# A change to a kernel

A Trainium2 kernel in Tile for eight cores. Each change is traced through the code before it is run; then its result is given, and at the end why.

## The inputs

From the reference program:

~~~python
kernel_name = 'mk_xattn_ffn_d1_seqx_r2_380688'
~~~

The reference program's inputs, by name, type and shape, before any split over the cores:

~~~text
x: bfloat16 [8, 512, 1024]
ctx_512: bfloat16 [8, 512, 256]
L0_ffn_select_weight: bfloat16 [8, 1024, 8]
L0_ffn_select_mean_diff: bfloat16 [8, 1024]
L0_ffn_imp_center: bfloat16 [8]
L0_ffn_imp_slope: bfloat16 [8]
L0_ffn_lora_update: bfloat16 [8, 1024, 8]
L0_ffn_lora_degen: bfloat16 [8, 1024, 8]
L0_ffn_bias_w: bfloat16 [8, 1024]
L0_ffn_debias_w: bfloat16 [8, 1024]
~~~

## The kernel

This version passes the check below.

~~~python
from contextlib import ExitStack
import concourse.bass as bass
from concourse import mybir
from concourse.kernels.custom_comms.operand import get_peer_info
from concourse.libnrt import ArmIdentity
BF = mybir.dt.bfloat16
F32 = mybir.dt.float32
ALU = mybir.AluOpType
ACTF = mybir.ActivationFunctionType
AX = mybir.AxisListType
ET = mybir.EngineType
E = 1024
EPS = 1e-5
SCALE = 1.0 / (32.0 ** 0.5)
KMAX2 = (75.0 / (32.0 * SCALE)) ** 2
NCH = 4
def input_shard_spec():
    s = (("core_a", "core_b", "hbm"), None, None)
    return {"x": s, "ctx_512": s}
def chip(arm):
    base = int(arm) - int(arm) % 8
    by_rank = {a.logical % 8: a.pa for a in (ArmIdentity(base + j, n=512) for j in range(8))}
    return [by_rank[r] for r in range(8)]
def kernel(tc, ins, outs):
    nc = tc.nc
    x, ctx = ins["x"], ins["ctx_512"]
    out = outs[0]
    st = ExitStack()
    const = st.enter_context(tc.sbuf_pool(name="const", bufs=1))
    work = st.enter_context(tc.sbuf_pool(name="work", bufs=3))
    fx = st.enter_context(tc.sbuf_pool(name="fx", bufs=2))
    ptp = st.enter_context(tc.sbuf_pool(name="ptp", bufs=5))
    ps_s = st.enter_context(tc.psum_pool(name="ps_s", bufs=2))
    ps_o = st.enter_context(tc.psum_pool(name="ps_o", bufs=1))
    ps_m = st.enter_context(tc.psum_pool(name="ps_m", bufs=1))
    x_all = const.tile([128, 4, E], BF, name="x_all")
    x_sb = [x_all[:, i, :] for i in range(4)]
    c_sb = const.tile([128, 4, 256], BF, name="c_sb")
    nc.sync.dma_start(out=x_sb[0][:, 0:512], in_=x[0, 0:128, 0:512])
    nc.scalar.dma_start(out=c_sb[:], in_=ctx[0].rearrange("(p c) e -> p c e", p=128))
    nc.sync.dma_start(out=x_sb[0][:, 512:1024], in_=x[0, 0:128, 512:1024])
    for qc in range(1, 4):
        nc.sync.dma_start(out=x_sb[qc], in_=x[0, qc * 128:(qc + 1) * 128, :])
    w_raw = const.tile([128, 8, 4, 16], BF, name="w_raw")
    u_raw = const.tile([128, 8, 4, 16], BF, name="u_raw")
    g_raw = const.tile([128, 8, 4, 16], BF, name="g_raw")
    mdb = const.tile([24, E], BF, name="mdb")
    dgT = const.tile([73, E], BF, name="dgT")
    mdn = const.tile([24, E], BF, name="mdn")
    nc.sync.dma_start(out=mdn[0:8, :], in_=ins["L0_ffn_select_mean_diff"][:, :])
    nc.sync.dma_start(out=mdn[8:16, :], in_=ins["L0_ffn_debias_w"][:, :])
    nc.sync.dma_start(out=mdn[16:24, :], in_=ins["L0_ffn_bias_w"][:, :])
    for t_, nm in ((w_raw, "L0_ffn_select_weight"), (u_raw, "L0_ffn_lora_update"), (g_raw, "L0_ffn_lora_degen")):
        for v in range(4):
            for g in range(2):
                nc.sync.dma_start(
                    out=t_[32 * v:32 * v + 32].rearrange("p n (h g) r -> p (n h) g r", h=2)[:, :, g],
                    in_=ins[nm].ap().rearrange("n (h v g p b) s -> v g p (n h) (b s)", h=2, v=4, g=2, p=32, b=2)[v, g])
    cen_b = const.tile([128, 8], BF, name="cen_b")
    slp_b = const.tile([128, 8], BF, name="slp_b")
    nc.scalar.dma_start(out=cen_b[:], in_=ins["L0_ffn_imp_center"].ap().rearrange("(o n) -> o n", o=1).broadcast_to([128, 8]))
    nc.scalar.dma_start(out=slp_b[:], in_=ins["L0_ffn_imp_slope"].ap().rearrange("(o n) -> o n", o=1).broadcast_to([128, 8]))
    ident = const.tile([128, 128], BF, name="ident")
    nc.gpsimd.memset(ident[:], 1.0)
    nc.gpsimd.affine_select(out=ident[:], in_=ident[:], compare_op=ALU.is_equal, fill=0.0, base=0,
                            pattern=[[-1, 128]], channel_multiplier=1)
    zed = const.tile([128, 512], BF, name="zed")
    nc.vector.memset(zed[:], 0.0)
    kT = const.tile([128, 2, 4, 128], BF, name="kT")
    v_sb = const.tile([128, 4, 8, 33], BF, name="v_sb")
    nc.gpsimd.memset(v_sb[:], 1.0)
    qT = [const.tile([128, 8, 128], BF, name=f"qT{i}") for i in range(4)]
    mhalf = const.tile([128, 1], F32, name="mhalf")
    nc.gpsimd.memset(mhalf[:], -0.5)
    def rstd(ve):
        rs = work.tile([128, 1], F32, tag="rs", name="rs")
        nc.gpsimd.tensor_tensor(out=rs[:], in0=ve[:], in1=mhalf[:], op=ALU.pow)
        return rs
    def prep_q(c):
        stt = work.tile([128, 2, 6], F32, tag="bst", name="bst")
        for hf in range(2):
            nc.vector.bn_stats(out=stt[:, hf, :], in_=x_sb[c][:, hf * 512:(hf + 1) * 512])
            if c and not hf:
                yield
        mv = work.tile([128, 2], F32, tag="mv", name="mv")
        nc.vector.bn_aggr(out=mv[:], in_=stt[:])
        ve = work.tile([128, 1], F32, tag="ve", name="ve")
        nc.vector.tensor_scalar_add(ve[:], mv[:, 1:2], EPS)
        rs = rstd(ve)
        yield
        q = [None, None]
        def norm(half):
            q[half] = work.tile([128, 4, 4, 32], BF, tag=f"q{half}", name="q")
            nc.vector.tensor_scalar(
                out=q[half][:].rearrange("p g v d -> p v g d"),
                in0=x_sb[c][:, half * 512:(half + 1) * 512].rearrange("p (v g d) -> p v g d", v=4, g=4),
                scalar1=mv[:, 0:1], scalar2=rs[:, 0:1], op0=ALU.subtract, op1=ALU.mult)
        def trans(half):
            pq = ps_m.tile([128, 4, 128], BF, tag="m", name="pq")
            for g in range(4):
                nc.tensor.transpose(pq[:, g, :], q[half][:, g].rearrange("p v d -> p (v d)"), ident[:])
            nc.vector.tensor_copy(qT[c][:, half * 4:half * 4 + 4, :], pq[:])
        norm(0)
        if c == 0:
            yield
        norm(1)
        yield
        if c == 1:
            pq = ps_m.tile([128, 8, 128], BF, tag="m", name="pq")
            for g in range(8):
                nc.tensor.transpose(pq[:, g, :], q[g // 4][:, g % 4].rearrange("p v d -> p (v d)"), ident[:])
            nc.vector.tensor_copy(qT[c][:], pq[:])
            yield
            return
        trans(0)
        yield
        trans(1)
        yield
    pk = [ps_s.tile([128, 4, 128], BF, tag="s", name=f"pk{i}") for i in range(2)]
    spot = ps_o.tile([128, 512], F32, tag="o", name="spot")
    def warm(k):
        for _ in range(k):
            nc.tensor.matmul(spot[:, 0:256], lhsT=zed[:, 0:128], rhs=zed[:, 0:256], start=True, stop=True)
    def prep_k(half):
        for t in range(4):
            nc.tensor.transpose(pk[half][:, t, :], c_sb[:, t, half * 128:(half + 1) * 128], ident[:])
    def copy_k(half, copy):
        copy(kT[:, half], pk[half][:])
    blk4 = const.tile([128, 4], BF, name="blk4")
    ones1 = const.tile([128, 1], BF, name="ones1")
    nc.vector.memset(ones1[:], 1.0)
    ksq = [const.tile([128, 4, 128], BF, name=f"ksq{i}") for i in range(2)]
    unsafe = const.tile([1, 1], mybir.dt.int32, name="unsafe")
    def k_norms():
        nrm = ps_s.tile([128, 2, 4, 4], F32, tag="s", name="nrm")
        for half in range(2):
            for t in range(4):
                nc.tensor.matmul(nrm[:, half, t, :], lhsT=ksq[half][:, t, :], rhs=blk4[:], start=True, stop=True)
        big = work.tile([128, 32], BF, tag="big", name="big")
        nc.vector.tensor_scalar(out=big[:], in0=nrm[:].rearrange("p a b c -> p (a b c)"), scalar1=KMAX2, scalar2=None,
                                op0=ALU.is_gt)
        yield
        cnt = ps_s.tile([1, 32], F32, tag="s", name="cnt")
        nc.tensor.matmul(cnt[:], lhsT=ones1[:], rhs=big[:], start=True, stop=True)
        nc.vector.tensor_reduce(out=unsafe[:], in_=cnt[:], axis=AX.X, op=ALU.max)
        yield
    def exact_attention():
        with tc.For_i(0, 4) as c:
            def xs(c0, w):
                return x_all[:, bass.ds(c, 1), bass.ds(c0, w)].rearrange("p o f -> p (o f)")
            stt = fx.tile([128, 2, 6], F32, tag="bst", name="bst")
            for hf in range(2):
                nc.vector.bn_stats(out=stt[:, hf, :], in_=xs(hf * 512, 512))
            mv = fx.tile([128, 2], F32, tag="mv", name="mv")
            nc.vector.bn_aggr(out=mv[:], in_=stt[:])
            ve = fx.tile([128, 1], F32, tag="ve", name="ve")
            nc.vector.tensor_scalar_add(ve[:], mv[:, 1:2], EPS)
            rs = fx.tile([128, 1], F32, tag="rs", name="rs")
            nc.gpsimd.tensor_tensor(out=rs[:], in0=ve[:], in1=mhalf[:], op=ALU.pow)
            qx = fx.tile([128, 2, 4, 128], BF, tag="qx", name="qx")
            for half in range(2):
                q = fx.tile([128, 4, 4, 32], BF, tag="q", name="q")
                nc.vector.tensor_scalar(
                    out=q[:].rearrange("p g v d -> p v g d"),
                    in0=xs(half * 512, 512).rearrange("p (v g d) -> p v g d", v=4, g=4),
                    scalar1=mv[:, 0:1], scalar2=rs[:, 0:1], op0=ALU.subtract, op1=ALU.mult)
                pq = ps_m.tile([128, 4, 128], BF, tag="m", name="pq")
                for g in range(4):
                    nc.tensor.transpose(pq[:, g, :], q[:, g].rearrange("p v d -> p (v d)"), ident[:])
                nc.vector.tensor_copy(qx[:, half], pq[:])
            with tc.For_i(0, 2) as half:
                ks = fx.tile([128, 512], BF, tag="ks", name="ks")
                nc.vector.tensor_copy(ks[:], kT[:, bass.ds(half, 1)].rearrange("p o c k -> p (o c k)"))
                vs = fx.tile([128, 4, 4, 33], BF, tag="vs", name="vs")
                nc.vector.tensor_copy(vs[:], v_sb[:, :, bass.ds(half * 4, 4), :])
                with tc.For_i(0, 4) as g:
                    qs = fx.tile([128, 128], BF, tag="qs", name="qs")
                    nc.vector.tensor_copy(qs[:], qx[:, bass.ds(half, 1), bass.ds(g, 1)].rearrange("p a b k -> p (a b k)"))
                    for kvl in range(4):
                        b = kvl * 32
                        sx = ps_s.tile([128, 512], F32, tag="s", name="sx")
                        nc.tensor.matmul(sx[:], lhsT=qs[b:b + 32, :], rhs=ks[b:b + 32, :],
                                         start=True, stop=True, tile_position=(b, 0))
                        nm = fx.tile([128, 1], F32, tag="nm", name="nm")
                        nc.vector.tensor_reduce(out=nm[:], in_=sx[:], axis=AX.X, op=ALU.max)
                        nc.vector.tensor_scalar(out=nm[:], in0=nm[:], scalar1=-SCALE, scalar2=None, op0=ALU.mult)
                        px = fx.tile([128, 4, 128], BF, tag="px", name="px")
                        nc.scalar.activation(out=px[:].rearrange("p c k -> p (c k)"), in_=sx[:], func=ACTF.Exp,
                                             scale=SCALE, bias=nm[:, 0:1])
                        pp = ps_m.tile([128, 4, 128], BF, tag="m", name="pp")
                        for t in range(4):
                            nc.tensor.transpose(pp[:, t, :], px[:, t, :], ident[:])
                        pxT = fx.tile([128, 4, 128], BF, tag="pxT", name="pxT")
                        nc.vector.tensor_copy(pxT[:], pp[:])
                        ox = ps_o.tile([128, 33], F32, tag="o", name="ox")
                        for t in range(4):
                            nc.tensor.matmul(ox[:], lhsT=pxT[:, t, :],
                                             rhs=vs[:, t, kvl, :],
                                             start=(t == 0), stop=(t == 3))
                        rx = fx.tile([128, 1], F32, tag="rx", name="rx")
                        nc.vector.reciprocal(rx[:], ox[:, 32:33])
                        xc = xs(half * 512 + g * 32 + kvl * 128, 32)
                        nc.vector.scalar_tensor_tensor(out=xc, in0=ox[:, 0:32], scalar=rx[:, 0:1], in1=xc,
                                                       op0=ALU.mult, op1=ALU.add)
        nc.vector.memset(kT[:], 0.0)
        nc.vector.memset(v_sb[:, :, :, 0:32], 0.0)
    wall = const.tile([128, 8, 8, 17], BF, name="wall")
    cmb = const.tile([128, 8, 17], F32, name="cmb")
    mean1 = const.tile([128, 128], BF, name="mean1")
    nc.gpsimd.memset(mean1[:], 1.0 / E)
    cen_s = const.tile([128, 8], F32, name="cen_s")
    FEAT = dict(h=2, v=4, g=2, p=32, b=2)
    def prep_ffn():
        nc.gpsimd.memset(dgT[64:73, :], 1.0)
        nc.gpsimd.tensor_tensor(out=cen_s[:], in0=cen_b[:], in1=slp_b[:], op=ALU.mult)
        nc.gpsimd.tensor_copy(wall[:, :, :, 0:8].rearrange("p k n s -> p n k s"),
                              w_raw[:].rearrange("p n j (b s) -> p n (j b) s", b=2))
        for hf in range(2):
            nc.vector.tensor_copy(mdb[:, hf * 512:hf * 512 + 512].rearrange("n (g v e) -> n v g e", g=2, v=4),
                                  mdn[:, hf * 512:hf * 512 + 512].rearrange("n (v g e) -> n v g e", g=2, v=4))
        yield
        pm = ps_m.tile([128, 8, 24], BF, tag="m", name="pm")
        mv_ = mdb[:].rearrange("n (j p b) -> n j b p", j=4, b=2)
        for kb in range(8):
            nc.tensor.transpose(pm[:, kb, :], mv_[:, kb // 2, kb % 2], ident[0:24, 0:24])
        mdT = const.tile([128, 8, 24], BF, name="mdT")
        nc.vector.tensor_copy(mdT[:], pm[:])
        yield
        nc.gpsimd.tensor_scalar(out=wall[:, :, :, 8], in0=mdT[:, :, 0:8], scalar1=-2.0, scalar2=None, op0=ALU.mult)
        nc.gpsimd.tensor_copy(wall[:, :, :, 9:17].rearrange("p k n s -> p n k s"),
                              u_raw[:].rearrange("p n j (b s) -> p n (j b) s", b=2))
        msk = const.tile([16, 8, 17], F32, name="msk")
        nc.gpsimd.memset(msk[:], -1.0)
        nc.gpsimd.memset(msk[:, :, 8:9], -0.5)
        nc.gpsimd.affine_select(out=msk[:, :, 0:9], in_=msk[:, :, 0:9], compare_op=ALU.is_equal, fill=0.0, base=0,
                                pattern=[[-1, 8], [0, 9]], channel_multiplier=1)
        nc.gpsimd.affine_select(out=msk[:, :, 9:17], in_=msk[:, :, 9:17], compare_op=ALU.is_equal, fill=0.0, base=-8,
                                pattern=[[-1, 8], [0, 8]], channel_multiplier=1)
        ones16 = const.tile([16, 128], F32, name="ones16")
        nc.gpsimd.memset(ones16[:], 1.0)
        yield
        gal = const.tile([128, 8, 8, 9], BF, name="gal")
        nc.gpsimd.tensor_copy(gal[:, :, :, 0:8].rearrange("p k n h -> p n k h"),
                              g_raw[:].rearrange("p n j (b h) -> p n (j b) h", b=2))
        nc.gpsimd.tensor_copy(gal[:, :, :, 8], mdT[:, :, 16:24])
        yield
        wk = [const.tile([128, 4 >> i, 136], F32 if i < 2 else BF, name=f"wk{i}") for i in range(3)]
        wv8 = wall[:].rearrange("p k n s -> p k (n s)")
        for i in range(3):
            a, m = (wv8, 4) if i == 0 else (wk[i - 1], 4 >> i)
            nc.gpsimd.tensor_tensor(out=wk[i][:], in0=a[:, 0:m], in1=a[:, m:2 * m], op=ALU.add)
        pc = ps_m.tile([16, 8, 17], F32, tag="m", name="pc")
        for kb in range(8):
            nc.tensor.matmul(pc[:].rearrange("p n s -> p (n s)"), lhsT=mdT[:, kb, 0:16],
                             rhs=wall[:, kb].rearrange("p n s -> p (n s)"), start=(kb == 0), stop=(kb == 7))
            if kb == 3:
                yield
        cm = const.tile([16, 8, 17], F32, name="cm")
        nc.vector.tensor_tensor(out=cm[:], in0=pc[:], in1=msk[:], op=ALU.mult)
        yield
        dv_ = dgT[0:72, :].rearrange("r (h v g p b) -> r h g b v p", **FEAT)
        def degen(hf):
            pd = ps_m.tile([72, 4, 128], BF, tag="m", name="pd")
            for kk in range(4):
                nc.tensor.transpose(pd[:, kk, :], gal[:, hf * 4 + kk].rearrange("p n h -> p (n h)"), ident[:])
            for g in range(2):
                nc.vector.tensor_copy(dv_[:, hf, g], pd[:, g * 2:g * 2 + 2].rearrange("r b (v p) -> r b v p", v=4))
        degen(0)
        yield
        degen(1)
        yield
        pcs = ps_m.tile([128, 136], F32, tag="m", name="pcs")
        nc.tensor.matmul(pcs[:], lhsT=mean1[:], rhs=wk[2][:, 0], start=True, stop=True)
        wm = const.tile([128, 136], BF, name="wm")
        nc.vector.tensor_copy(wm[:], pcs[:])
        for hf in range(2):
            wv = wall[:, hf * 4:hf * 4 + 4].rearrange("p k n s -> p k (n s)")
            nc.gpsimd.tensor_tensor(out=wv, in0=wv, in1=wm[:].unsqueeze(1).broadcast_to([128, 4, 136]),
                                    op=ALU.subtract)
        yield
        pb = ps_m.tile([128, 136], F32, tag="m", name="pb")
        nc.tensor.matmul(pb[:], lhsT=ones16[:], rhs=cm[:].rearrange("p n s -> p (n s)"), start=True, stop=True)
        nc.vector.tensor_copy(cmb[:].rearrange("p n s -> p (n s)"), pb[:])
        yield
    prio = const.tile([128, 8], F32, name="prio")
    nc.gpsimd.iota(prio[:], pattern=[[-1, 8]], base=8, channel_multiplier=0, allow_small_or_imprecise_dtypes=True)
    prn = [const.tile([128, 8, 18], F32, name=f"prn{ci}") for ci in range(NCH)]
    for ci in range(NCH):
        nc.vector.memset(prn[ci][:, :, 17:18], 1.0)
    x2 = [const.tile([128, E], BF, name=f"x2_{ci}") for ci in range(NCH)]
    xT = [const.tile([128, 8, 128], BF, name=f"xT{ci}") for ci in range(NCH)]
    PIECES = [[(0, E)], [(0, E)], [(0, 512), (512, 512)], [(c0, 256) for c0 in range(0, E, 256)]]
    SEM0 = [0, 1, 2, 4]
    gat = [[const.tile([128, 8, w], BF, name=f"gat{ci}_{c0}") for c0, w in PIECES[ci]] for ci in range(NCH)]
    bst2 = [const.tile([128, 4, 6], F32, name=f"bst2_{ci}") for ci in range(NCH)]
    class Round:
        def __init__(self, ci, half, gp, left):
            self.ci, self.half, self.gp, self.left, self.po = ci, half, gp, left, None
            self.closing = half == 1 and gp == 1
    def heads():
        for ci in range(NCH):
            for half in range(2):
                for gp in range(2):
                    r = Round(ci, half, gp, 8)
                    for gi in range(2):
                        for kvl in range(4):
                            yield ci, r, half, gp * 2 + gi, kvl
    def qk_exp(hs):
        sc = ps_s.tile([128, 3, 4, 128], F32, tag="s", name="sc")
        nc.tensor.matmul(sc[:, 0].rearrange("p t k -> p (t k)"), lhsT=zed[:, 0:128], rhs=zed[:], start=True, stop=True)
        for t in range(4):
            for i, (ci, r, half, g, kvl) in enumerate(hs):
                b = kvl * 32
                nc.tensor.matmul(sc[:, i, t], lhsT=kT[b:b + 32, half, t, :],
                                 rhs=qT[ci][b:b + 32, half * 4 + g], start=True, stop=True, tile_position=(b, 0))
        pt = ptp.tile([128, 3, 4, 128], BF, tag="pt", name="pt")
        n = len(hs)
        nc.scalar.activation(out=pt[:, 0:n].rearrange("p a b c -> p (a b c)"),
                             in_=sc[:, 0:n].rearrange("p a b c -> p (a b c)"), func=ACTF.Exp, scale=SCALE)
        while pre:
            pre.pop(0)()
        return pt
    def fv(r):
        j = r.half * 2 + r.gp
        return x2[r.ci][:, j * 256:j * 256 + 256]
    def natural(ap, c0, w):
        v0, h0 = c0 % 512 // 128, c0 // 512
        return ap.rearrange("p (h g v e) -> p h v g e", h=2, g=2, v=4)[:, h0, v0:v0 + w // 128]
    def pv(hd, pt):
        ci, r, half, g, kvl = hd
        if r.po is None:
            r.po = ps_o.tile([128, 8, 33], F32, tag="o", name="po")
        for t in range(4):
            nc.tensor.matmul(r.po[:, kvl * 2 + g % 2, :], lhsT=pt[:, t, :],
                             rhs=v_sb[:, t, half * 4 + kvl, :], start=(t == 0), stop=(t == 3))
        r.left -= 1
        if r.left:
            return
        rc = work.tile([128, 8], F32, tag="rc", name="rc")
        nc.vector.reciprocal(rc[:], r.po[:, :, 32])
        on = work.tile([128, 8, 32], F32, tag="on", name="on")
        nc.vector.tensor_tensor(out=on[:], in0=r.po[:, :, 0:32],
                                in1=rc[:].unsqueeze(2).broadcast_to([128, 8, 32]), op=ALU.mult)
        eng = nc.vector if r.closing else nc.gpsimd
        eng.tensor_tensor(out=fv(r).rearrange("p (k e) -> p k e", k=4),
                          in0=x_sb[ci][:, half * 512:half * 512 + 512].rearrange("p (k g e) -> p k g e", k=4, g=2)[:, :, r.gp],
                          in1=on[:].rearrange("p (k g) d -> p k (g d)", g=2), op=ALU.add)
    def stats(r):
        nc.vector.bn_stats(out=bst2[r.ci][:, r.half * 2 + r.gp, :], in_=fv(r))
    def turn(*rr):
        n = 2 * len(rr)
        ptr = pst([128, n, 128], BF, "ptr")
        for i in range(n):
            xv = fv(rr[i // 2]).rearrange("t (p b) -> t b p", b=2)
            nc.tensor.transpose(ptr[:, i, :], xv[:, i % 2], ident[:])
        j = (rr[0].half * 2 + rr[0].gp) * 2
        if tail[0]:
            yield
        nc.vector.tensor_copy(xT[rr[0].ci][:, j:j + n], ptr[:])
        yield
    tail = [False]
    spare = [False]
    pre = []
    turns = [0]
    def pst(shape, dt, name):
        turns[0] += spare[0]
        if turns[0] % 3:
            return ps_s.tile(shape, dt, tag="s", name=name)
        return ps_m.tile(shape, dt, tag="m", name=name)
    def ffn(ci, cc):
        mv = work.tile([128, 2], F32, tag="mv2", name="mv2")
        nc.vector.bn_aggr(out=mv[:], in_=bst2[ci][:])
        ve = work.tile([128, 1], F32, tag="ve2", name="ve2")
        nc.vector.tensor_scalar_add(ve[:], mv[:, 1:2], EPS)
        rs = rstd(ve)
        if tail[0]:
            yield
        sm = work.tile([128, 3], F32, tag="sm", name="sm")
        nc.gpsimd.tensor_scalar(out=sm[:, 0:1], in0=rs[:], scalar1=-1.0, scalar2=None, op0=ALU.mult)
        nc.gpsimd.tensor_scalar(out=sm[:, 1:2], in0=rs[:], scalar1=1.0, scalar2=None, op0=ALU.add)
        nc.gpsimd.tensor_tensor(out=sm[:, 2:3], in0=rs[:], in1=mv[:, 0:1], op=ALU.mult)
        hh = work.tile([128, 1], F32, tag="hh", name="hh")
        nc.vector.reciprocal(hh[:], ve[:])
        nc.vector.tensor_scalar(out=hh[:], in0=hh[:], scalar1=-E * EPS, scalar2=float(E), op0=ALU.mult, op1=ALU.add)
        yield
        pr = pst([128, 8, 17], F32, "pr")
        for kb in range(8):
            nc.tensor.matmul(pr[:].rearrange("p n s -> p (n s)"), lhsT=xT[ci][:, kb],
                             rhs=wall[:, kb].rearrange("p n s -> p (n s)"), start=(kb == 0), stop=(kb == 7))
            if kb == 3 and not tail[0]:
                yield
        df = work.tile([128, 8, 8], F32, tag="df", name="df")
        den = work.tile([128, 8], F32, tag="den", name="den")
        num = work.tile([128, 8], F32, tag="num", name="num")
        nc.vector.scalar_tensor_tensor(out=prn[ci][:, :, 0:17], in0=pr[:], scalar=rs[:, 0:1], in1=cmb[:],
                                       op0=ALU.mult, op1=ALU.add)
        nc.vector.tensor_scalar_add(den[:], prn[ci][:, :, 8], hh[:, 0:1])
        nc.vector.tensor_tensor(out=df[:], in0=prn[ci][:, :, 0:8], in1=prn[ci][:, :, 0:8], op=ALU.mult)
        nc.vector.reciprocal(den[:], den[:])
        nc.vector.tensor_reduce(out=num[:], in_=df[:], axis=AX.X, op=ALU.add)
        nc.vector.tensor_tensor(out=den[:], in0=den[:], in1=slp_b[:], op=ALU.mult)
        nc.vector.tensor_tensor(out=num[:], in0=num[:], in1=den[:], op=ALU.mult)
        nc.vector.tensor_tensor(out=num[:], in0=num[:], in1=cen_s[:], op=ALU.subtract)
        ez = work.tile([128, 8], F32, tag="ez", name="ez")
        def expz():
            nc.scalar.activation(out=ez[:], in_=num[:], func=ACTF.Exp, scale=-1.0)
        if tail[0]:
            expz()
        else:
            pre.append(expz)
        yield
        dd = work.tile([128, 8], F32, tag="dd", name="dd")
        nc.vector.tensor_scalar_add(dd[:], ez[:], 1.0)
        dm = work.tile([128, 1], F32, tag="dm", name="dm")
        nc.vector.tensor_reduce(out=dm[:], in_=dd[:], axis=AX.X, op=ALU.min)
        oh = work.tile([128, 8], F32, tag="oh", name="oh")
        nc.vector.scalar_tensor_tensor(out=oh[:], in0=dd[:], scalar=dm[:, 0:1], in1=prio[:],
                                       op0=ALU.is_equal, op1=ALU.mult)
        gm = work.tile([128, 1], F32, tag="gm", name="gm")
        nc.vector.reciprocal(gm[:], dm[:])
        cm = work.tile([128, 1], F32, tag="cm", name="cm")
        nc.vector.tensor_reduce(out=cm[:], in_=oh[:], axis=AX.X, op=ALU.max)
        z = work.tile([128, 73], BF, tag="z", name="z")
        nc.vector.tensor_scalar(out=z[:, 72:73], in0=gm[:], scalar1=-1.0, scalar2=sm[:, 2:3], op0=ALU.add, op1=ALU.mult)
        nc.vector.tensor_scalar(out=oh[:], in0=oh[:], scalar1=cm[:, 0:1], scalar2=gm[:, 0:1],
                                op0=ALU.is_equal, op1=ALU.mult)
        nc.vector.tensor_tensor(out=z[:, 0:72].rearrange("p (n s) -> p n s", s=9), in0=prn[ci][:, :, 9:18],
                                in1=oh[:].unsqueeze(2).broadcast_to([128, 8, 9]), op=ALU.mult)
        x_scale = work.tile([128, 1], F32, tag="xsc", name="x_scale")
        nc.vector.tensor_scalar(out=x_scale[:], in0=gm[:], scalar1=sm[:, 0:1], scalar2=sm[:, 1:2], op0=ALU.mult, op1=ALU.add)
        if ci == NCH - 1:
            xs = work.tile([128, 256], F32, tag="xs", name="xs")
            nc.vector.tensor_scalar(out=xs[:].rearrange("p (v g e) -> p v g e", g=2, e=64), in0=natural(x2[ci][:], 0, 256),
                                    scalar1=x_scale[:, 0:1], scalar2=None, op0=ALU.mult)
        yield
        pz = pst([73, 128], BF, "pz")
        nc.tensor.transpose(pz[:], z[:], ident[:])
        zT = work.tile([73, 128], BF, tag="zT", name="zT")
        nc.vector.tensor_copy(zT[:], pz[:])
        yield
        for pi, (c0, w) in enumerate(PIECES[ci]):
            y = gat[ci][pi]
            for c1 in range(0, w, 512):
                w1 = min(w, 512)
                cs = c0 + c1
                pf = pst([128, w1], F32, "pf")
                nc.tensor.matmul(pf[:], lhsT=zT[:], rhs=dgT[:, cs:cs + w1], start=True, stop=True)
                if ci == NCH - 1 and pi == 0:
                    nc.vector.tensor_tensor(out=y[:, 0, :], in0=pf[:], in1=xs[:], op=ALU.add)
                    continue
                yv = y[:, 0, c1:c1 + w1].rearrange("p (v g e) -> p v g e", g=2, e=64)
                pv_ = pf[:].rearrange("p (v g e) -> p v g e", g=2, e=64)
                for g in range(2):
                    nc.vector.scalar_tensor_tensor(out=yv[:, :, g], in0=natural(x2[ci][:], cs, w1)[:, :, g],
                                                   scalar=x_scale[:, 0:1], in1=pv_[:, :, g], op0=ALU.mult, op1=ALU.add)
                if c1 + 512 < w:
                    yield
            sem = cc.sems[SEM0[ci] + pi]
            for arm in tc.SwitchCoreId([ET.Pool], n=256):
                rank = arm.logical % 8
                pas = chip(arm)
                if rank == 0:
                    cc.wait_entry_barrier(synchronizes=[y[:, 1:8, :]])
                    cc.wait_inc(sem, sum(get_peer_info(pas[r], pas[0]).peer_dma_mask.bit_count()
                                         for r in range(1, 8)), acquire=[y[:, 1:8, :]])
                else:
                    p = get_peer_info(arm.pa, pas[0])
                    cc.remote_dma(y[:, rank, :], y[:, 0, :], remote_sem=sem, pid=p.peer_pid,
                                  routing_id=p.peer_routing_id, dma_engine_mask=p.peer_dma_mask)
            if ci < NCH - 1:
                for arm in tc.SwitchCoreId([ET.SP], n=256):
                    if arm.logical % 8 == 0:
                        nc.sync.dma_start(out=out[:, ci * 128:ci * 128 + 128, c0:c0 + w].rearrange("r t f -> t r f"),
                                          in_=y[:])
            yield
        if ci == NCH - 1:
            for arm in tc.SwitchCoreId([ET.SP], n=256):
                if arm.logical % 8 == 0:
                    for pi, (c0, w) in enumerate(PIECES[ci]):
                        nc.sync.dma_start(out=out[0, ci * 128:ci * 128 + 128, c0:c0 + w], in_=gat[ci][pi][:, 0, :])
                    for pi, (c0, w) in enumerate(PIECES[ci]):
                        nc.sync.dma_start(
                            out=out[1:8, ci * 128:ci * 128 + 128, c0:c0 + w].rearrange("r t f -> t r f"),
                            in_=gat[ci][pi][:, 1:8, :])
    with tc.collective(replica_groups=[list(range(8))], shared_outs=[g[:, 1:8, :] for gs in gat for g in gs],
                       sems=8) as cc:
        A, B, C = 0, 1, 2
        sched = {}
        def plan(gen, k0, *when):
            for dk, slot in when:
                sched.setdefault((k0 + dk, slot), []).append(gen)
        def run(k, slot):
            for gen in sched.pop((k, slot), []):
                next(gen, None)
        man = tc.manual_schedule(engines={ET.PE, ET.Activation, ET.DVE, ET.Pool})
        man.__enter__()
        pq0 = prep_q(0)
        next(pq0)
        nc.vector.tensor_reduce(out=blk4[:], in_=ident[:].rearrange("p (k d) -> p k d", d=32), axis=AX.X, op=ALU.max)
        warm(13)
        prep_k(0)
        prep_k(1)
        warm(4)
        for hf in range(2):
            nc.scalar.activation(out=ksq[hf][:], in_=pk[hf][:], func=ACTF.Square)
        copy_k(1, nc.scalar.copy)
        copy_k(0, nc.vector.tensor_copy)
        nc.gpsimd.tensor_copy(v_sb[:, :, :, 0:32], c_sb[:].rearrange("p c (k d) -> p c k d", d=32))
        kn = k_norms()
        next(pq0)
        next(kn)
        warm(4)
        next(pq0)
        next(kn)
        next(pq0)
        warm(3)
        flag = nc.values_load(unsafe[0:1, 0:1], min_val=0, max_val=128)
        with tc.If(flag > 0, preferred_fallthrough_block=False):
            exact_attention()
        plan(pq0, 1, (0, C))
        plan(prep_q(1), 0, (1, B), (1, C), (2, C), (3, C))
        plan(prep_ffn(), 0, (1, B), (2, C), (3, B), (3, C), (4, B), (4, C), (5, C), (6, C), (7, B), (8, B))
        plan(prep_q(2), 8, (-4, C), (-3, B), (2, C), (4, B), (8, B))
        plan(prep_q(3), 16, (-1, B), (1, C), (2, C), (4, B), (8, B))
        hs = list(heads())
        todo = []
        pts = []
        def after(h):
            nonlocal first, last_turn
            k, slot = (h + 1) // 4 + 1 - (h % 4 == 3), B if h % 4 == 1 else C
            r = hs[h][1] if h >= 0 else None
            if slot == C:
                if r is not None and r.left == 0:
                    j = r.half * 2 + r.gp
                    if h == len(hs) - 1:
                        last_turn = turn(r)
                        next(last_turn)
                    elif j == 0:
                        first = r
                    elif j == 1:
                        plan(turn(first, r), k + 1, (2, C) if r.ci == 0 else (0, C))
                    elif j == 2:
                        first = r
                        if r.ci == NCH - 1:
                            plan(turn(r), k + 1, (0, C))
                    else:
                        plan(turn(first, r), k + 1, (0, B))
                    if r.closing:
                        stats(r)
                    else:
                        todo.append((k + 1, r))
                if k and k % 8 == 0 and k < 32:
                    plan(ffn(k // 8 - 1, cc), k, (1, B), (2, B), (3, B), (4, C), (6, B),
                         (6, C), (7, B) if k == 24 else (7, C), (8, C), (8, C))
            run(k, slot)
            if slot == C:
                while todo and todo[0][0] <= k:
                    stats(todo.pop(0)[1])
        first = last_turn = None
        done = 0
        tiles = [hs[i:i + 3] for i in range(0, len(hs), 3)]
        for i in range(len(tiles) + 1):
            if i < len(tiles):
                pts.append(qk_exp(tiles[i]))
                spare[0] = i == len(tiles) - 1
            if i == 0:
                run(0, B)
                run(0, C)
                continue
            n = 0
            while done < (3 * i - 3 if i < len(tiles) else len(hs)) and n < (4 if i < len(tiles) else 16):
                tail[0] = done >= len(hs) - 4
                pv(hs[done], pts[done // 3][:, done % 3])
                if done % 2:
                    after(done)
                done += 1
                n += 1
                if done % 8 == 0 and i < len(tiles):
                    break
        for key in sorted(sched):
            run(*key)
        end = ffn(NCH - 1, cc)
        next(end)
        next(last_turn)
        for _ in end:
            pass
        man.__exit__(None, None, None)
    st.close()
~~~

## The check

Each version is built for the chip and then run in the instruction-level simulator with its race detector on. The run must end, and the outputs must be finite and agree with the reference within bounds. A version can fail by a data race, a semaphore race, a deadlock, NaN or inf, wrong values, a read of memory that it has not written, or a refusal by the build. The simulator fills memory that was never written with NaN and refuses most reads of bytes that still belong to an earlier tile. Tile gives a tile its slot at its first write; tiles of one tag take their slots in the order in which the code first writes them, while other ready work may be reordered; a deadlock over slots is found when the kernel is built.

## Change 1, to the kernel above

~~~diff
--- before.py
+++ after.py
@@ -69,6 +69,14 @@
     kT = const.tile([128, 2, 4, 128], BF, name="kT")
     v_sb = const.tile([128, 4, 8, 33], BF, name="v_sb")
     nc.gpsimd.memset(v_sb[:], 1.0)
+    HEAT = 768
+    other = [0]
+    def transpose(out, in_):
+        other[0] += in_.shape[-1] if len(in_.shape) == 2 else 128
+        nc.tensor.transpose(out, in_, ident[0:in_.shape[0], 0:in_.shape[0]])
+    def matmul(out, n, **kw):
+        other[0] += n
+        nc.tensor.matmul(out, **kw)
     qT = [const.tile([128, 8, 128], BF, name=f"qT{i}") for i in range(4)]
     mhalf = const.tile([128, 1], F32, name="mhalf")
     nc.gpsimd.memset(mhalf[:], -0.5)
@@ -98,7 +106,7 @@
         def trans(half):
             pq = ps_m.tile([128, 4, 128], BF, tag="m", name="pq")
             for g in range(4):
-                nc.tensor.transpose(pq[:, g, :], q[half][:, g].rearrange("p v d -> p (v d)"), ident[:])
+                transpose(pq[:, g, :], q[half][:, g].rearrange("p v d -> p (v d)"))
             nc.vector.tensor_copy(qT[c][:, half * 4:half * 4 + 4, :], pq[:])
         norm(0)
         if c == 0:
@@ -108,7 +116,7 @@
         if c == 1:
             pq = ps_m.tile([128, 8, 128], BF, tag="m", name="pq")
             for g in range(8):
-                nc.tensor.transpose(pq[:, g, :], q[g // 4][:, g % 4].rearrange("p v d -> p (v d)"), ident[:])
+                transpose(pq[:, g, :], q[g // 4][:, g % 4].rearrange("p v d -> p (v d)"))
             nc.vector.tensor_copy(qT[c][:], pq[:])
             yield
             return
@@ -222,7 +230,7 @@
         pm = ps_m.tile([128, 8, 24], BF, tag="m", name="pm")
         mv_ = mdb[:].rearrange("n (j p b) -> n j b p", j=4, b=2)
         for kb in range(8):
-            nc.tensor.transpose(pm[:, kb, :], mv_[:, kb // 2, kb % 2], ident[0:24, 0:24])
+            transpose(pm[:, kb, :], mv_[:, kb // 2, kb % 2])
         mdT = const.tile([128, 8, 24], BF, name="mdT")
         nc.vector.tensor_copy(mdT[:], pm[:])
         yield
@@ -251,7 +259,7 @@
             nc.gpsimd.tensor_tensor(out=wk[i][:], in0=a[:, 0:m], in1=a[:, m:2 * m], op=ALU.add)
         pc = ps_m.tile([16, 8, 17], F32, tag="m", name="pc")
         for kb in range(8):
-            nc.tensor.matmul(pc[:].rearrange("p n s -> p (n s)"), lhsT=mdT[:, kb, 0:16],
+            matmul(pc[:].rearrange("p n s -> p (n s)"), 136, lhsT=mdT[:, kb, 0:16],
                              rhs=wall[:, kb].rearrange("p n s -> p (n s)"), start=(kb == 0), stop=(kb == 7))
             if kb == 3:
                 yield
@@ -262,7 +270,7 @@
         def degen(hf):
             pd = ps_m.tile([72, 4, 128], BF, tag="m", name="pd")
             for kk in range(4):
-                nc.tensor.transpose(pd[:, kk, :], gal[:, hf * 4 + kk].rearrange("p n h -> p (n h)"), ident[:])
+                transpose(pd[:, kk, :], gal[:, hf * 4 + kk].rearrange("p n h -> p (n h)"))
             for g in range(2):
                 nc.vector.tensor_copy(dv_[:, hf, g], pd[:, g * 2:g * 2 + 2].rearrange("r b (v p) -> r b v p", v=4))
         degen(0)
@@ -307,7 +315,13 @@
                             yield ci, r, half, gp * 2 + gi, kvl
     def qk_exp(hs):
         sc = ps_s.tile([128, 3, 4, 128], F32, tag="s", name="sc")
-        nc.tensor.matmul(sc[:, 0].rearrange("p t k -> p (t k)"), lhsT=zed[:, 0:128], rhs=zed[:], start=True, stop=True)
+        fill, other[0] = HEAT - other[0], 0
+        if fill < 128:
+            other[0] = min(-fill, 384)
+        for f0 in range(0, fill if fill >= 128 else 0, 512):
+            w = min(fill - f0, 512)
+            nc.tensor.matmul(sc[:, f0 // 512].rearrange("p t k -> p (t k)")[:, 0:w], lhsT=zed[:, 0:128],
+                             rhs=zed[:, 0:w], start=True, stop=True)
         for t in range(4):
             for i, (ci, r, half, g, kvl) in enumerate(hs):
                 b = kvl * 32
@@ -352,7 +366,7 @@
         ptr = pst([128, n, 128], BF, "ptr")
         for i in range(n):
             xv = fv(rr[i // 2]).rearrange("t (p b) -> t b p", b=2)
-            nc.tensor.transpose(ptr[:, i, :], xv[:, i % 2], ident[:])
+            transpose(ptr[:, i, :], xv[:, i % 2])
         j = (rr[0].half * 2 + rr[0].gp) * 2
         if tail[0]:
             yield
@@ -385,7 +399,7 @@
         yield
         pr = pst([128, 8, 17], F32, "pr")
         for kb in range(8):
-            nc.tensor.matmul(pr[:].rearrange("p n s -> p (n s)"), lhsT=xT[ci][:, kb],
+            matmul(pr[:].rearrange("p n s -> p (n s)"), 136, lhsT=xT[ci][:, kb],
                              rhs=wall[:, kb].rearrange("p n s -> p (n s)"), start=(kb == 0), stop=(kb == 7))
             if kb == 3 and not tail[0]:
                 yield
@@ -434,7 +448,7 @@
                                     scalar1=x_scale[:, 0:1], scalar2=None, op0=ALU.mult)
         yield
         pz = pst([73, 128], BF, "pz")
-        nc.tensor.transpose(pz[:], z[:], ident[:])
+        transpose(pz[:], z[:])
         zT = work.tile([73, 128], BF, tag="zT", name="zT")
         nc.vector.tensor_copy(zT[:], pz[:])
         yield
@@ -444,7 +458,7 @@
                 w1 = min(w, 512)
                 cs = c0 + c1
                 pf = pst([128, w1], F32, "pf")
-                nc.tensor.matmul(pf[:], lhsT=zT[:], rhs=dgT[:, cs:cs + w1], start=True, stop=True)
+                matmul(pf[:], w1 // 2, lhsT=zT[:], rhs=dgT[:, cs:cs + w1], start=True, stop=True)
                 if ci == NCH - 1 and pi == 0:
                     nc.vector.tensor_tensor(out=y[:, 0, :], in0=pf[:], in1=xs[:], op=ALU.add)
                     continue
@@ -566,7 +580,10 @@
             if i == 0:
                 run(0, B)
                 run(0, C)
+                warm(5)
                 continue
+            if i == 1:
+                warm(2)
             n = 0
             while done < (3 * i - 3 if i < len(tiles) else len(hs)) and n < (4 if i < len(tiles) else 16):
                 tail[0] = done >= len(hs) - 4
~~~

### Trace

1. The hunks in order.
   - After `v_sb`: adds `HEAT = 768`, the list `other`, and the helpers `transpose` and `matmul`, which count columns and forward to TensorE.
   - `prep_q` (twice), `prep_ffn` (`pm`, `pc`, `pd`), `turn` (`ptr`) and `ffn` (`pr`, `pz`, `pf`): calls go through the helpers. The tiles and tags `m`, `s` are unchanged.
   - `qk_exp`: one 512-column filler matmul into `sc[:, 0]` becomes zero, one or two fillers into `sc[:, 0]` and `sc[:, 1]`, sized by `other`.
   - Main loop: `warm(5)` at the end of trip `i == 0` and `warm(2)` in trip `i == 1`, after its `qk_exp`. Both write `spot`, tag `o` of `ps_o`.

2. The helpers. `transpose` picks `ident[0:in_.shape[0], 0:in_.shape[0]]`. For `q[half][:, g]` rearranged, the input is [128, 128] and the identity 128 by 128. For `mv_[:, kb // 2, kb % 2]` the input is [24, 128], which gives `ident[0:24, 0:24]`, the slice the old line spelled out. For `gal` rearranged to [128, 72] and for `z` [128, 73], the identity is 128 by 128 and the outputs are [72, 128] and [73, 128], as before. `ident` is written by `memset` and `affine_select` before any of these calls. `matmul(out, n, **kw)` passes `lhsT`, `rhs`, `start`, `stop` on and consumes `n`. `other` is a list and is mutated in place, so no `nonlocal` is needed. The operands that reach the engine are the old ones.

3. Does the filler in `qk_exp` go outside `sc`, or leave a read uncovered?
   - With `other[0] == 0`, `fill` is 768: `f0 = 0` writes 512 columns of `sc[:, 0]`, and `f0 = 512` writes 256 columns of `sc[:, 1]`. Each matmul stays in one 2 KiB bank, since each `sc[:, i]` is 4 × 128 fp32 values.
   - With `other[0] = 512`, `fill` is 256 and only `sc[:, 0][:, 0:256]` is written.
   - With `other[0] = 1024`, `fill` is −256, `other[0]` becomes 256, and the range is empty.
   - `fill` cannot exceed 768, because `other[0]` never goes negative: if `fill < 128` and positive, `min(-fill, 384)` is negative. That corrects the claim: for `fill = 100`, `other[0]` becomes −100, so a later `fill` can reach 768 + 127 = 895. The second filler is then 383 wide, still inside `sc[:, 1]`, and `f0` never reaches 1024.

4. Is every byte that the Exp reads written when the fillers are short or absent? The loop `for t in range(4)` over `hs` writes `sc[:, i, t]` for every `i < n` with `start=True`, 128 columns each, all 128 partitions. The activation reads `sc[:, 0:n]`. There are 4 × 2 × 2 × 8 = 128 heads, so 43 tiles, the last with two heads; its `sc[:, 2]` is neither written nor read. The fillers come before these matmuls on TensorE, and the Trainium skill's PSUM page says PSUM writes land in issue order for matmuls, so zeros do not overwrite scores. The scores' `start=True` overwrites instead of accumulating onto the fillers. Nothing is left unwritten.

5. Row tiles in one bank: for a given `i` all four `t` use the same `kvl`, hence the same `b`, and each `i` has its own bank. The full-array filler precedes them, as the old filler did, and now may also touch the bank of `i = 1`. Does that put an ACT read next to a PE write in one bank? The fillers and scores belong to the same tile `sc`, and the slot is handed over only after the earlier tile's accessors, so that closes.

6. Now `spot`. It is declared by
   `spot = ps_o.tile([128, 512], F32, tag="o", name="spot")`
   in `ps_o = ... psum_pool(name="ps_o", bufs=1)`. Tag `o` therefore has a single slot. PSUM leaves no room for more: `ps_s` takes 2 × 3 banks, `ps_o` one, `ps_m` one, eight in all.

7. Users of tag `o`, in code order after the change:
   - `spot`: first written in `warm(13)`, then `warm(4)`, `warm(4)`, `warm(3)`.
   - `ox`: `ox = ps_o.tile([128, 33], F32, tag="o", name="ox")` inside `exact_attention()`, called under `with tc.If(flag > 0, ...)`. Its first write is `nc.tensor.matmul(ox[:], ...)`.
   - `spot` again: `warm(5)` at the end of `i == 0`, and `warm(2)` at `i == 1`.
   - `po`: `r.po = ps_o.tile([128, 8, 33], F32, tag="o", name="po")` in `pv`, first reached in trip `i == 2`, since at `i == 1` the bound is `3 * 1 - 3 = 0` and no head is taken.

8. Can `ox` get the slot before the late warms? A tile's release depends on all its accessors. Before the change the last accessor of `spot` was `warm(3)`, ahead of `flag = nc.values_load(...)` and the `If`, so `ox` and later `po` followed in turn. Now the last accessor is the second matmul of `warm(2)`. `ox` needs the only slot, so it needs `spot` released, which needs `warm(5)` and `warm(2)` done.

9. Can the late warms run before `ox` instead? They are written after the `If` block, and PE is under `tc.manual_schedule(engines={ET.PE, ...})`, so the written order holds on PE. An `If` is also scheduled as a discrete unit whose instructions cannot interleave with those outside. So `warm(5)` follows the whole block, and the block cannot obtain its slot. The fact that `flag` is 0 for ordinary data does not help, because slots are assigned when the kernel is built, for both outcomes of the branch. The suspicion stands: `ox` waits for `spot`, and `spot` waits for what stands behind `ox`.

10. Is `po` also caught? Its first write comes after `warm(2)`, so taken alone it would be fine. The cycle rests on `ox` alone. `spot` is written without any reader, which changes nothing, since writers count as accessors.

11. Weighing. The helpers and the variable filler hold. The late `warm` calls extend the life of `spot` across the exact path's `ox` in a one-slot tag, on every schedule, and the build must meet this before any simulation. The expected failure is a slot deadlock found at build time.

Verdict before the run: it deadlocks (chance of passing: 4 in 100).

### Result

The version deadlocked.

~~~text
concourse.bass_interp.DeadlockException: Deadlock detected!
Tile ox_391 (needed by I-308, BassTileConditionalBlock from kernel.py::532) is waiting for a slot of tag 'o' of pool 'ps_o' (bufs=1); all of that tag's slots are held by spot_176.
If the tiles on a line above must be live at the same time, raise bufs= for their tag or give some of them another tag.
Core 0, ins I-468, InstMatmult from kernel.py::323 deadlocked waiting for instruction I-308, BassTileConditionalBlock from kernel.py::532 to start in instruction I-468
Core 0, ins I-468, InstMatmult from kernel.py::323 deadlocked waiting for instruction I-444, InstMatmult from kernel.py::190 to start in instruction I-468
Core 0, ins I-469, InstMatmult from kernel.py::328 deadlocked waiting for instruction I-465, InstMemset from kernel.py::213 to complete in instruction I-469
Core 0, ins I-469, InstMatmult from kernel.py::328 deadlocked waiting for instruction I-444, InstMatmult from kernel.py::190 to start in instruction I-469
Core 0, ins I-469, InstMatmult from kernel.py::328 deadlocked waiting for instruction I-468, InstMatmult from kernel.py::323 to start in instruction I-469
Core 0, ins I-470, InstMatmult from kernel.py::328 deadlocked waiting for instruction I-465, InstMemset from kernel.py::213 to complete in instruction I-470
Core 0, ins I-470, InstMatmult from kernel.py::328 deadlocked waiting for instruction I-469, InstMatmult from kernel.py::328 to start in instruction I-470
Core 0, ins I-470, InstMatmult from kernel.py::328 deadlocked waiting for instruction I-468, InstMatmult from kernel.py::323 to start in instruction I-470
Core 0, ins I-470, InstMatmult from kernel.py::328 deadlocked waiting for instruction I-444, InstMatmult from kernel.py::190 to start in instruction I-470
Core 0, ins I-471, InstMatmult from kernel.py::328 deadlocked waiting for instruction I-465, InstMemset from concourse/ke
~~~

## Trying a fix

Steps 8 and 9 found it: `ox_391` in block I-308 wants the sole slot of tag `o`, held by `spot_176` because `warm(5)` and `warm(2)` extend its life. Those warms need their own tile, taken after the `If`; both calls can share it, as no `po` is written between them.

~~~diff
--- before.py
+++ after.py
@@ -581,4 +581,5 @@
                 run(0, B)
                 run(0, C)
+                spot = ps_o.tile([128, 512], F32, tag="o", name="spot")
                 warm(5)
                 continue
~~~

`spot` is a local of `kernel`, so `warm` sees the new binding. The first tile then ends at `warm(3)`, and tag `o` passes in written order to `ox`, the second `spot` and `po`, which starts at `i == 2`. PSUM stays at eight banks. The variable fillers have not yet been simulated; they stay inside `sc` and the scores overwrite them, so only a small risk remains there. Chance of passing: 90 in 100.

The patched version passed the check.

The run confirms that a second tile for the late warms ends the deadlock, and that the helpers and the variable fillers pass along with it; no run tested those hunks alone, and the patched version was not run on a chip. The patch cures the fault for the check. It keeps all of change 1, and the only order that the new tile adds for `warm(5)` is behind the last uses of `ox`. The tile could also be taken directly after the `If` block.

## Why change 1 failed

A tile's slot is released only after all of the tile's accessors, and the block, which writes `ox`, cannot start while `spot` holds the only slot of tag `o`. The rule is Tile's release rule, and the message bears it out. Before the change, `warm(3)` was the last access to `spot` and stood ahead of the `If`, so the one slot of tag `o` passed to the exact path and then to `po` without a cycle.

On a chip. The build stops while the instructions are being ordered, so no program exists and nothing reaches a chip.

The trace in hindsight. The forecast was right, by the true cause. Steps 7 to 9 decided it.

One step is false in part. Step 3 says "`fill` cannot exceed 768, because `other[0]` never goes negative" and then withdraws it in the same step; the true bound is 895, from `other[0]` down to −127, as the correction says.

The result settles the question of step 8, whether `ox` could take the slot first: it could not. The patched version passing the check shows that, together, the fillers and helpers of steps 2 to 5 do no damage in the simulator.

To carry over. When a change adds a use of an existing tile after a block that needs a slot of the same tag, check where that tile's last access now falls against the block's first write, and whether the tag has another slot free, even if the branch is not expected to run.
